# A change to a kernel

A Trainium2 kernel in raw Bass. Each change is traced through the code before it is run; then its result is given, and at the end why.

## The inputs

From the reference program:

~~~python
kernel_name = 'mk_macaron_d1_jaxref_r4_378d84'
~~~

The reference program's inputs, by name, type and shape:

~~~text
L0_attn_x: float32 [4, 1024, 256]
L0_attn_log_dt: float32 [256]
L0_attn_log_A_real: float32 [256, 32]
L0_attn_A_imag: float32 [256, 32]
L0_attn_C_real: float32 [256, 32]
L0_attn_C_imag: float32 [256, 32]
L0_attn_W: float32 [256, 256]
L0_attn_b: float32 [256]
L0_ffn_w1_w: float32 [1024, 256]
L0_ffn_w1_s: float32 [1024]
L0_ffn_w2_w: float32 [1024, 256]
L0_ffn_w2_s: float32 [1024]
L0_ffn_h1_w: float32 [1024, 1024]
L0_ffn_h1_s: float32 [1024]
L0_ffn_h2_w: float32 [1024, 1024]
L0_ffn_h2_s: float32 [1024]
L0_ffn_w3_w: float32 [256, 1024]
L0_ffn_w3_s: float32 [256]
~~~

## The kernel

This version passes the check below. Parts that the changes do not touch are left out, as marked.

~~~python
from contextlib import ExitStack
import concourse.bass as bass
import numpy as np
from concourse import mybir
ALU = mybir.AluOpType
ACT = mybir.ActivationFunctionType
F32 = mybir.dt.float32
F32R = mybir.dt.float32r
I32 = mybir.dt.int32
AX_X = mybir.AxisListType.X
P = 128
B, L, D, N2, HID = 4, 1024, 256, 32, 1024
TOK = L // 2
TILES = 2 * B
ALL = 2 * TILES
J = TOK // P
KD = D // P
KH = HID // P
# ... lines 19 to 25 left out
SEEDS = 10
EXPS = SEEDS // 2
NV, NU = 8, 4
PIECE = 16
PIECES = P // PIECE
SPAN = NU * NV
CHUNK = 2048
LINE = 512
WEIGHTS = (2 * KD + 2 * KH) * HID + KH * D
N_CHUNKS = WEIGHTS // CHUNK
# ... lines 36 to 41 stand in the diff
NEG = (3, 6, 7)
C_C, C_S, C_NCI, C_CD, C_SD = 0, 8, 16, 24, 25
C_M, C_N, C_H, C_RE, C_IM, C_NRE = 26, 27, 28, 30, 31, 32
C_C4, C_S4, C_CA, C_SA = 33, 34, 35, 37
N_SMALL = 39
# ... lines 47 to 73 left out
def at_u(T, k):
    return T * PER_U + k + 1
def at_gate(T, m):
# ... lines 77 to 82 stand in the diff
    return (T - 3) // 2 if T in (5, 7, 9, 11) else None
def second_of(T):
# ... lines 85 to 88 left out
    if T in (1, 2):
        return 13, 14
    if T in (3, 4):
# ... lines 92 to 98 left out
    if T in (1, 2):
# ... lines 100 to 107 left out
TABLES = {(2, 17): 0, (2, 19): 1, (2, 21): 2, (2, 23): 3, (3, 9): 4, (3, 11): 5, (3, 15): 6, (3, 17): 7}
FACTORS = {(2, 18): 0, (2, 20): 1, (2, 22): 2, (3, 8): 3, (3, 10): 4, (3, 14): 5, (3, 16): 6, (3, 18): 7}
MASKED = {(2, 19): 0, (2, 21): 1, (2, 23): 2, (3, 9): 3, (3, 11): 4, (3, 15): 5, (3, 17): 6, (3, 19): 7}
MULTIPLIED = {(2, 21): 0, (2, 23): 1, (3, 8): 2, (3, 11): 3, (3, 13): 4, (3, 17): 5, (3, 19): 6, (3, 21): 7}
def norm_calls():
    calls = [("early", 0), ("late", 0)]
    for T in range(ALL):
# ... lines 115 to 121 left out
def build(nc, a, out):
    ctx = ExitStack()
    with ctx:
        def sem(name):
            return ctx.enter_context(nc.semaphore(name))
        def scratch(name, shape):
            return nc.dram_tensor(name, shape, F32, kind="Internal").ap()
# ... lines 129 to 134 stand in the diff
        arena = ctx.enter_context(nc.sbuf_tensor("arena", [P, arena_bytes // 4], F32))
        base = (nc.sbuf_base - arena_bytes + 31) // 32 * 32
        size = lambda shape: 4 * int(np.prod(shape[1:]))
        def zone(start, *tensors):
            made = []
            for name, shape, *dt in tensors:
                made.append(nc.alloc_sbuf_tensor_at(name, shape, dt[0] if dt else F32, offset=base + start))
                start += (size(shape) + 31) // 32 * 32
            assert start <= arena_bytes - 32, (start, arena_bytes)
            return (*made, start)
        scales, small, single, LAST = zone(0, ("scales", [P, 4, KH]), ("small", [P, N_SMALL]), ("single", [P, 4]))
# ... lines 146 to 165 stand in the diff
        wtop, pair = hid_b_lo[:, KH - 1, 2:3], hid_b_lo[:, KH - 1, 0:2]
        zhi, zlo = hid_b_hi[:, 0:KD], hid_b_lo[:, 0:KD]
        zb, wb, fb, tt, ks, tables, stats, mv, vare, rstd, _ = zone(
# ... lines 169 to 175 left out
        par, _ = zone(TAB0, ("par", [P, 5, P]))
        tmp, ea, ek, er, et, _ = zone(
# ... lines 178 to 182 left out
        sn, cs, x12, _ = zone(ZS, ("sn", [P, SEEDS, P]), ("cs", [P, SEEDS, P]), ("x12", [P, 2, P]))
        assert _ <= TAB0
        xt, et1, et2, _ = zone(ZS, ("xt", [P, 2, P, NU]), ("et1", [P, P, NU]), ("et2", [P, P, NU]))
        gm, tab, gr, pt, _ = zone(ZS, ("gm", [P, PIECE, 2, SPAN]), ("tab", [P, 2, PIECE, SPAN]),
                                  ("gr", [P, PIECE, SPAN]), ("pt", [P, PIECE, SPAN]))
        assert _ <= TAB0
        ct, _ = zone(TAB0, ("ct", [P, 2, P, 3]))
        kt = zb[:, :, :].rearrange("p u d -> p (u d)").rearrange("p (g a r j) -> p a g r j", g=4, j=2, a=A8)
        ps = ctx.enter_context(nc.psum_tensor("ps", [P, 8, 512], F32))
# ... lines 192 to 195 left out
        s_placed, s_raw_d, s_raw, s_scales, s_ahead = (sem(n) for n in (
# ... lines 197 to 199 left out
        s_step, s_arg, s_fun, s_seed, s_copied, s_units, s_tabled, s_turned, s_factor, s_masked = (sem(n) for n in (
            "s_step", "s_arg", "s_fun", "s_seed", "s_copied", "s_units", "s_tabled", "s_turned", "s_factor", "s_masked"))
        s_tap, s_kev, s_kd, s_kt = (sem(n) for n in ("s_tap", "s_kev", "s_kd", "s_kt"))
        s_xg, s_xr, s_xst, s_z2st = (sem(n) for n in ("s_xg", "s_xr", "s_xst", "s_z2st"))
        s_bn, s_mv, s_stat, s_rstd, s_z, s_z2 = (sem(n) for n in ("s_bn", "s_mv", "s_stat", "s_rstd", "s_z", "s_z2"))
        s_half = sem("s_half")
        s_pair = sem("s_pair")
        s_zt, s_zhi, s_zlo, s_u, s_act, s_gate, s_ghi, s_glo, s_hi, s_split, s_o, s_upd, s_x = (sem(n) for n in (
            "s_zt", "s_zhi", "s_zlo", "s_u", "s_act", "s_gate", "s_ghi", "s_glo", "s_hi", "s_split", "s_o", "s_upd",
            "s_x"))
        s_zb, s_dv, s_r4, s_rb, s_ef, s_cpe, s_xe, s_ei, s_sce, s_uvp = (sem(n) for n in (
            "s_zb", "s_dv", "s_r4", "s_rb", "s_ef", "s_cpe", "s_xe", "s_ei", "s_sce", "s_uvp"))
        s_of, s_cpo, s_ab, s_oi, s_sco, s_inv, s_yt, s_tr, s_g, s_pj, s_x2, s_x2st = (sem(n) for n in (
            "s_of", "s_cpo", "s_ab", "s_oi", "s_sco", "s_inv", "s_yt", "s_tr", "s_g", "s_pj", "s_x2", "s_x2st"))
# ... lines 214 to 219 stand in the diff
        def turned(i):
            return ks[:, i % 2] if i < 6 else tt[:, :, :] if i == 6 else fb[:, 0:4]
        def bank(i, n=1):
            return ps[:, i:i + n, :].rearrange("p a b -> p (a b)")
        def units(i):
            return ps[:, i, :].rearrange("p (u d) -> p u d", u=2)
        def rows(dram, tile):
            return dram[tile * TOK:(tile + 1) * TOK, :].rearrange("(j p) d -> p j d", p=P)
        def chunk(c):
# ... lines 229 to 238 stand in the diff
                at -= n
        @block.sync
        def _(sp):
            def load_weights(first, last):
                for c in range(first, last):
                    sp.dma_start(raw(c), a["weights"][:, chunk(c)]).then_inc(s_w[c], 16)
# ... lines 245 to 248 left out
            for n, cols in enumerate(FIRST.values()):
                if n == 3:
                    sp.dma_start(scales[:, :, :], a["scales"]).then_inc(s_scales, 16)
                sp.dma_start(by_columns(raws)[:, :, cols], by_columns(a["weights"])[:, :, cols]).then_inc(s_first[n], 16)
# ... lines 253 to 259 left out
            with sp.If(sp.value_load(flag[0:1, 0:1], min_val=0, max_val=0xFFF * P) != 0):
                sp.dma_start(w_d, a["weights"]).then_inc(s_raw_d, 16)
                sp.wait_ge(s_raw_d, 16)
# ... lines 263 to 270 stand in the diff
            def store_x(T):
                sp.wait_ge(s_x, T + 1)
                sp.dma_start(rows(x1_d if T < TILES else out, T % TILES), xin[:, :, :]).then_inc(s_xst, 16)
            def source(T):
                return rows(a["x"] if T < TILES else x2_d, T % TILES)
            def load_next(T):
                if T + 1 < ALL:
# ... lines 278 to 280 left out
                    sp.dma_start(gz[:, :, :], source(T + 1)).then_inc(s_xg, 16)
# ... lines 282 to 313 left out
            def turn_taps():
# ... lines 315 to 318 left out
                for b in range(4):
                    home = zb[32 * b:32 * b + 32].rearrange("t u d -> t (u d)").rearrange("t (g f) -> t g f", g=4)
                    sp.dma_start(home, by_block[b]).then_inc(s_kt, 16)
            for T in range(ALL):
# ... lines 323 to 342 left out
                elif second:
# ... lines 344 to 351 left out
                    for g in range(2):
                        sp.dma_start(wb[:, g * J:(g + 1) * J], rows(x1_d, 2 * (second - 1) + g)).then_inc(s_xc, 16)
                    if T <= TILES:
                        load_residual(T)
                    if second < B:
# ... lines 357 to 362 stand in the diff
                sp.wait_ge(s_x, ALL + j)
                sp.dma_start(rows(out, TILES - 1)[:, j], xin[:, j]).then_inc(s_xst, 16)
            sp.wait_ge(s_xst, 16 * (ALL - 1 + J))
        @block.gpsimd
        def _(pool):
            G = nc.gpsimd
            G.memset(ones[:, :], 1.0)
            G.memset(expo[:, :], -0.5).then_inc(s_one, 1)
# ... lines 371 to 409 left out
        def _(act):
            A = nc.scalar.activation
            def hidden(T, k, func, scale):
                if k < KH:
                    act.wait_ge(s_half, at_gate(T, k))
                else:
                    act.wait_ge(s_u, at_u(T, k))
                if k < ACT_SLOTS:
                    if T:
                        act.wait_ge(s_split, at_split(T - 1, k + PER_U - ACT_SLOTS))
                elif k - ACT_SLOTS < KH:
                    act.wait_ge(s_gate, at_gate(T, k - ACT_SLOTS))
                else:
                    act.wait_ge(s_split, at_split(T, k - ACT_SLOTS))
                source = 2 * (k % 2) if k < KH else bank_of(T, k)
# ... lines 425 to 430 stand in the diff
            def z_high(T):
                act.wait_ge(s_zt, T)
                A(zhi.rearrange("p k n -> p (k n)"), bank(0, 2), ACT.Copy).then_inc(s_zhi, 1)
            def z_first():
                for j in range(J):
                    act.wait_ge(s_ztj, j + 1)
                    A(zf[:, :, j * P:(j + 1) * P], ps[:, j, 0:KD * P].rearrange("p (k t) -> p k t", k=KD),
                      ACT.Copy).then_inc(s_zfj, 1)
            def sines():
                act.wait_ge(s_arg, 3)
                A(sn[:, :], cs[:, :], ACT.Sin, scale=TWO_PI_DOWN).then_inc(s_fun, 1)
# ... lines 442 to 509 left out
            def spectral(T, k):
                first, second = first_of(T), second_of(T)
                if T == 3 and k == 21:
                    act.wait_ge(s_tap, PIECES)
                    sums = ps[:, 4:8, :].rearrange("p n c -> p (n c)").rearrange("p (f a b) -> p b a f", a=A8, b=4)
                    homes = wb[:, :, :].rearrange("p u d -> p (u d)").rearrange("p (b a f) -> p b a f", b=4, a=A8)
                    for b in range(4):
                        last = A(homes[:, b], sums[:, b], ACT.Copy)
                    last.then_inc(s_kev, 1)
                if T == 4:
                    if k == 15:
                        copy_even(0)
                    if k == 19:
                        copy_odd(0)
                    for i, after in enumerate((16, 16, 18, 19)):
                        if k == after:
                            finish_taps(i)
                if first and k == 14:
                    copy_even(first)
                if first and k == 20:
                    scale_even(first)
                if second and k == 14:
                    scale_odd(second)
                if second and k == 21:
                    gelus(second)
# ... lines 535 to 541 left out
            for T in range(ALL):
# ... lines 543 to 555 left out
                load_table(ACT.Gelu)
                if T == 0:
# ... lines 558 to 566 stand in the diff
                if T == 4:
                    for i in (4, 5, 6, 7):
# ... lines 569 to 572 left out
        def _(dve):
# ... lines 574 to 630 left out
            def prepare(T, k):
# ... lines 632 to 700 left out
                if (T, k) in ((1, 21), (2, 8)):
                    part = 2 - T
# ... lines 703 to 722 left out
                if T == 2 and k == 16:
                    dve.wait_ge(s_turned, 1)
                    V.scalar_tensor_tensor(ure[:, 0], ure[:, 0], col(C_IM), xt[:, 0], ALU.mult, ALU.add)
                    step(V.scalar_tensor_tensor(uim[:, 0], uim[:, 0], col(C_IM), xt[:, 1], ALU.mult, ALU.add))
                if (T, k) in TABLES:
                    make_table(TABLES[T, k])
                if (T, k) in FACTORS:
                    make_factors(FACTORS[T, k])
            def lift(i):
                return x12[:, i].unsqueeze(2).to_broadcast([P, P, NU])
            def powers_product(out_, n, x, y, i):
                q = slice(n * PIECE, (n + 1) * PIECE)
                wide = [P, PIECE, NU, NV]
                out_, extra = (t.rearrange("p q (u v) -> p q u v", v=NV) for t in (out_, pt[:, :, :]))
                for to, u, v in ((out_, x, vre), (extra, y, vim)):
                    last = V.tensor_tensor(to, u[:, i, q].unsqueeze(3).to_broadcast(wide),
                                           v[:, i, q].unsqueeze(2).to_broadcast(wide), ALU.mult)
                step(last)
                return V.tensor_tensor(out_, out_, extra, ALU.add)
            def make_table(n):
                if n >= 2:
                    dve.wait_ge(s_tap, n - 1)
                step(powers_product(tab[:, n % 2], n, uim, ure, 0))
            def make_factors(n):
                if n:
                    dve.wait_ge(s_masked, n)
                powers_product(gr[:, :, :], n, ure, uim, 1).then_inc(s_factor, 1)
# ... lines 750 to 1051 left out
            def weigh_bits():
                done = N_CHUNKS - 1
# ... lines 1054 to 1057 left out
                part = low[:, 0:CHUNK // 4]
# ... lines 1059 to 1062 left out
            def gate(T, m):
# ... lines 1064 to 1069 left out
                V.scalar_tensor_tensor(gated[:, m % 2], bank(2 * (m % 2) + 1), scales[:, 1, m:m + 1],
                                       act_o[:, m % ACT_SLOTS], ALU.mult, ALU.mult).then_inc(s_gate, 1)
            def gated_low(T, m):
                dve.wait_ge(s_ghi, at_gate(T, m))
                V.tensor_tensor(hid_a_lo[:, m], gated[:, m % 2], hid_a_hi[:, m].bitcast(F32),
                                ALU.subtract).then_inc(s_glo, 1)
            def split(T, k):
                hi, lo = (hid_b_hi, hid_b_lo) if k < 2 * KH else (hid_a_hi, hid_a_lo)
                source = act_o[:, k % ACT_SLOTS]
                dve.wait_ge(s_act, at_u(T, k))
# ... lines 1080 to 1085 stand in the diff
                                zhi.rearrange("p k n -> p (k n)").bitcast(F32), ALU.subtract).then_inc(s_zlo, 1)
            V.memset(act_o[:, 0], 0.0).then_inc(s_blank, 1)
            dve.wait_ge(s_one, 1)
            V.tensor_copy(pair, ones[:, :].to_broadcast([P, 2])).then_inc(s_pair, 1)
# ... lines 1090 to 1096 left out
            for T in range(ALL):
# ... lines 1098 to 1108 left out
                if T == 0:
                    for c in (8, 9, 10):
                        check_weights(c)
                    weigh_bits()
                    first_exponents()
# ... lines 1114 to 1124 stand in the diff
                    turn(6)
                    turn(7)
# ... lines 1127 to 1149 left out
        def _(pe):
            MM = nc.tensor.matmul
# ... lines 1152 to 1179 left out
            def first_products():
                pe.wait_ge(s_first[0], 16)
                for half in range(2):
                    pe.wait_ge(s_zfj, 2 * half + 2)
                    at = slice(half * 2 * P, (half + 1) * 2 * P)
# ... lines 1185 to 1188 left out
                last.then_inc(s_u, 1)
            def layer_one(T, m, dt):
                if T == 0 and m in FIRST:
                    pe.wait_ge(s_first[list(FIRST).index(m)], 16)
# ... lines 1193 to 1198 stand in the diff
                else:
                    pe.wait_ge(s_act, at_u(T, m - 2))
                cols, o = slice(m * P, (m + 1) * P), 2 * (m % 2)
                z_parts = (zhi, zlo) if T else (zf[:, :, :],)
                product(bank(o), w1 if T else first(0), cols, z_parts, KD, dt).then_inc(s_half, 1)
                if m >= 2:
# ... lines 1205 to 1217 stand in the diff
                if k == 2 * KH:
                    ready = lambda kk: pe.wait_ge(s_split, at_split(T, KH + kk))
                weight, cols, source = of_hidden(k)
                product(bank(bank_of(T, k)), weight, cols, source, KH, dt, ready).then_inc(s_u, 1)
            def sum_bits():
                pe.wait_ge(s_pair, 1)
                pe.wait_ge(s_wmax, 1)
                MM(ps[0:1, 4, 0:2], wtop, pair, start=True, stop=True).then_inc(s_wsum, 1)
            def hidden_ahead(k):
                if k < KH + 4:
# ... lines 1228 to 1236 stand in the diff
                    MM(bank(bank_of(0, k)), weight[:, kk, cols], hi[:, kk], start=kk == 0, stop=False)
                    if kk < KH - 1:
                        MM(bank(bank_of(0, k)), weight[:, kk, cols], lo[:, kk], start=False, stop=False)
# ... lines 1240 to 1271 stand in the diff
                    r, g = divmod(n * PIECE + i, 4)
                    width = 2 * SPAN
                    at = r % 8 * width
                    last = MM(ps[SPAN * g:SPAN * (g + 1), 4 + r // 8, at:at + width], tab[:, n % 2, i],
                              gm[:, i].rearrange("p j a -> p (j a)"), start=True, stop=True)
                last.then_inc(s_tap, 1)
# ... lines 1278 to 1284 left out
            def flat(x):
# ... lines 1286 to 1341 left out
            def spectral(T, k):
                first, second = first_of(T), second_of(T)
                if T == 4 and k == 0:
                    mirror_taps()
                if T == 4 and k == 14:
                    forward_even(0)
                if T == 4 and k == 19:
                    forward_odd(0)
                if first and k == 14:
                    forward_even(first)
                if first and k == 20:
                    inverse_even(first)
                if second and k == 15:
# ... lines 1355 to 1373 stand in the diff
                        project(second_of(T))
                    if T + 1 < ALL:
# ... lines 1376 to 1382 stand in the diff
            first_products()
            for m in range(1, KH):
                layer_one(0, m, F32)
            for k in range(KH, KH + AHEAD):
                hidden_ahead(k)
            pe.wait_ge(s_flag, 1)
            long_weights = pe.value_load(flag[0:1, 0:1], min_val=0, max_val=0xFFF * P)
# ... lines 1390 to 1401 stand in the diff
         "s4d": (P, 5, P), "proj": (P, KD, D), "bias": (P, D), "tables": (P, 6, P),
         "small": (P, N_SMALL), "ident": (P, P), "flip": (P, P)}
def blocks(m):
    return m.reshape(-1, P, m.shape[-1]).transpose(1, 0, 2)
def kernel(**inputs):
# ... lines 1407 to 1410 left out
    s = lambda n: g["L0_attn_" + n]
# ... lines 1412 to 1417 stand in the diff
    ldt = np.broadcast_to(s("log_dt")[:, None], (D, N2))
    lay["s4d"] = np.stack([rows_(m) for m in (ldt, s("log_A_real"), s("A_imag"), s("C_real"), s("C_imag"))], 1)
    lay["proj"] = blocks(s("W").T)
    lay["bias"] = np.broadcast_to(s("b"), (P, D))
    for name, m in shape_constants().items():
        lay[name] = m.astype(np.float32)
    nc = _bacc.Bacc("TRN2", target_bir_lowering=False, num_devices=1)
    arrays, a = {}, {}
    for name, shape in NAMES.items():
# ... lines 1427 to 1432 left out
    back = np.empty(L, np.int64)
    back[order] = np.arange(L)
    return y[:, back]
~~~

## The check

Each version is built for the chip and then run in the instruction-level simulator with its race detector on. The run must end, and the outputs must be finite and agree with the reference within bounds. A version can fail by a data race, a semaphore race, a deadlock, NaN or inf, wrong values, a read of memory that it has not written, or a refusal by the build. The simulator fills memory that was never written with NaN and refuses most reads of bytes that still belong to an earlier tile. The race detector takes semaphore waits and drains, with what follows from them, as order. Queue order serves between TensorE's matmuls and transposes, except in the row-tile case below; on another engine it does not order a compute instruction's write after an earlier compute instruction's read, whatever the distance. It also counts as data races, when nothing orders them, two engines on one PSUM bank and 32-partition quadrant, reads included; two matmuls from different row tiles of one tiling mode into one bank and quadrant; and two Pool instructions in which different Q7 cores both read or both write the same 16 partitions, the cores being counted from each operand's start partition. A wait on an engine's compute instruction covers its earlier compute instructions. Most reads of SBUF or PSUM bytes last written under another tensor's name are refused, padding included.

## Change 1, to the kernel above

~~~diff
--- before.py
+++ after.py
@@ -36,6 +36,10 @@
 AHEAD = 5
 FIRST = {0: slice(0, 128), 1: slice(128, 256), 2: slice(256, 512), 4: slice(512, 1024)}
 WARM_UP = (512, 512, 256)
+SEVEN_FROM = 2
+HALF = TOK // 2
+NEAR, FAR = slice(0, HALF), slice(HALF, TOK)
+FRONT_CHUNKS = 6
 PER_U = 3 * KH
 ACT_SLOTS = 3
 FREQ = (0, 4, 2, 6, 1, 5, 3, 7)
@@ -77,6 +81,14 @@
     return T * KH + m + 1
 def at_split(T, k):
     return T * 2 * KH + (k - KH) + 1
+def seven(T):
+    return T >= SEVEN_FROM
+def rounds(T):
+    return T - SEVEN_FROM + 1
+def at_pair(T, q):
+    return (T - SEVEN_FROM) * 4 + q + 1
+def at_block_pair(T, g):
+    return (T - SEVEN_FROM) * 2 + g + 1
 def bank_of(T, k):
     return {KH + 4: 5, KH + 5: 6}.get(k, k % 4) if T == 0 else k % 4
 def first_of(T):
@@ -129,6 +141,7 @@
         x1_d, x2_d = scratch("x1_d", (TILES * TOK, D)), scratch("x2_d", (TILES * TOK, D))
         z2_d = scratch("z2_d", (TILES * TOK, D))
         w_d = scratch("w_d", (P, WEIGHTS))
+        s_d = scratch("s_d", (P, 4, CHUNK))
         k_d = scratch("k_d", (P, 8, 4, D))
         t_d = scratch("t_d", (P, 8 * D))
         arena_bytes = (nc.sbuf_usable_end - nc.sbuf_base - 64) // 32 * 32
@@ -146,20 +159,30 @@
         LAST += (LINE - 64 - base - LAST) % LINE
         w3, FRONT = zone(LAST, ("w3", [P, KH, D], F32R))
         raw_3, _ = zone(LAST, ("raw_3", [P, KH * D]))
-        flag, expo, FRONT = zone(FRONT, ("flag", [P, 1], I32), ("expo", [P, J]))
+        flags, expo, FRONT = zone(FRONT, ("flags", [P, 2], I32), ("expo", [P, J]))
+        flag, flag_2 = flags[:, 0:1], flags[:, 1:2]
         assert (base + FRONT) % LINE == 0
         w1, w2, h1, h2, W0 = zone(FRONT, ("w1", [P, KD, HID], F32R), ("w2", [P, KD, HID], F32R),
-                                  ("h1", [P, KH, HID], F32R), ("h2", [P, KH, HID], F32R))
+                                  ("h1", [P, KH, KH, P], F32R), ("h2", [P, KH, HID], F32R))
+        front, at_hs = zone(FRONT, ("front", [P, 3, 2, 4, HALF], F32R))
+        front_f, _ = zone(FRONT, ("front_f", [P, 3, 2, 4, HALF]))
+        hs, _ = zone(at_hs, ("hs", [P, 3, 4, TOK], F32R))
         raws, _ = zone(FRONT, ("raws", [P, WEIGHTS - KH * D]))
         assert _ == W0
         s3, ident, flip, X0 = zone(W0, ("s3", [P, D]), ("ident", [P, P]), ("flip", [P, P]))
         assert (base + X0) % LINE == 0
-        count, warm, ones = (single[:, i:i + 1] for i in range(3))
+        count, warm, ones, top = (single[:, i:i + 1] for i in range(4))
         hid_a_hi, hid_a_lo, hid_b_hi, hid_b_lo, xin, act_o, gz, Z0 = zone(
             X0, ("hid_a_hi", [P, KH, TOK], F32R), ("hid_a_lo", [P, KH, TOK], F32R),
             ("hid_b_hi", [P, KH, TOK], F32R), ("hid_b_lo", [P, KH, TOK], F32R),
             ("xin", [P, J, D]), ("act_o", [P, ACT_SLOTS, TOK]), ("gz", [P, J, D]))
         HB = X0 + 2 * 4 * KH * TOK
+        back, _ = zone(X0 + 4 * KH * TOK * 2, ("back", [P, 4, 2, 4, HALF], F32R))
+        back_f, _ = zone(X0 + 4 * KH * TOK * 2, ("back_f", [P, 4, 2, 4, HALF]))
+        fifth, _ = zone(X0 + 4 * KH * TOK, ("fifth", [P, KH, TOK]))
+        fifth = fifth[:, KH - 2:, FAR]
+        B11, T2, T4 = range(3)
+        B22, B21, T1, T3 = range(4)
         zf, low, _ = zone(HB, ("zf", [P, KD, TOK]), ("low", [P, CHUNK], I32))
         assert _ <= HB + 4 * KH * TOK
         gated = gz[:, :, :].rearrange("p j d -> p (j d)").rearrange("p (m n) -> p m n", m=2)
@@ -214,6 +237,15 @@
         s_prod, s_pre, s_preo, s_wt, s_xc, s_bias = (sem(n) for n in (
             "s_prod", "s_pre", "s_preo", "s_wt", "s_xc", "s_bias"))
         s_mir, s_l1k, s_turn, s_kfin = (sem(n) for n in ("s_mir", "s_l1k", "s_turn", "s_kfin"))
+        s_front, s_rw, s_spare, s_top, s_topsum, s_flag_2, s_s3home = (sem(n) for n in (
+            "s_front", "s_rw", "s_spare", "s_top", "s_topsum", "s_flag_2", "s_s3home"))
+        s_rh = [sem(f"s_rh{n}") for n in range(4)]
+        s_sum_st = [sem(f"s_sum_st{n}") for n in range(4)]
+        s_sum_ld = [sem(f"s_sum_ld{n}") for n in range(3)]
+        s_hi_a, s_lo_a, s_t1, s_t2, s_t4, s_hi_b, s_hi_t, s_lo_t, s_hi_u, s_lo_u = (sem(n) for n in (
+            "s_hi_a", "s_lo_a", "s_t1", "s_t2", "s_t4", "s_hi_b", "s_hi_t", "s_lo_t", "s_hi_u", "s_lo_u"))
+        s_p1, s_p1c, s_p5, s_p5c, s_p6, s_sum1, s_sum2, s_chi = (sem(n) for n in (
+            "s_p1", "s_p1c", "s_p5", "s_p5c", "s_p6", "s_sum1", "s_sum2", "s_chi"))
         s_ksl = [sem("s_ksl0"), sem("s_ksl1")]
         s_kst = [sem("s_kst0"), sem("s_kst1")]
         block = ctx.enter_context(nc.Block())
@@ -229,10 +261,17 @@
             return slice(c * CHUNK, (c + 1) * CHUNK)
         def raw(c):
             return raws[:, chunk(c)] if c < N_CHUNKS - 1 else raw_3[:, :]
+        h2_raw = raws[:, (2 * KD + KH) * HID:].rearrange("p (k n) -> p k n", n=HID)
+        A11, A12 = h2_raw[:, 0::2, 0:TOK], h2_raw[:, 1::2, 0:TOK]
+        A21, A22 = h2_raw[:, 0::2, TOK:], h2_raw[:, 1::2, TOK:]
+        def stage(i):
+            return raw(i).rearrange("p (k n) -> p k n", k=4)
+        def flat_of(t):
+            return t.rearrange("p k n -> p (k n)") if len(t.shape) == 3 else t.rearrange("p m k n -> p (m k n)")
         def place(c):
             at = c * CHUNK
-            for t in (w1, w2, h1, h2, w3):
-                flat = t[:, :, :].rearrange("p k n -> p (k n)")
+            for t in (w1[:, :, :], w2[:, :, :], h1[:, :, :, :], h2[:, :, :], w3[:, :, :]):
+                flat = flat_of(t)
                 n = flat.shape[1]
                 if at < n:
                     return flat[:, at:at + CHUNK]
@@ -263,8 +302,8 @@
                 sp.wait_ge(s_placed, N_CHUNKS)
                 sp.wait_ge(s_ahead, AHEAD)
                 at = 0
-                for t in (w1, w2, h1, h2, w3):
-                    flat = t[:, :, :].rearrange("p k n -> p (k n)")
+                for t in (w1[:, :, :], w2[:, :, :], h1[:, :, :, :], h2[:, :, :], w3[:, :, :]):
+                    flat = flat_of(t)
                     sp.dma_start(flat.bitcast(F32), w_d[:, at:at + flat.shape[1]]).then_inc(s_raw, 16)
                     at += flat.shape[1]
                 sp.wait_ge(s_raw, 16 * 5)
@@ -357,6 +396,9 @@
                         load_batch(second + 1)
                 else:
                     load_residual(T)
+                if T == SEVEN_FROM - 2:
+                    for c in range(FRONT_CHUNKS):
+                        sp.dma_start(w_d[:, chunk(c)], a["weights"][:, chunk(c)]).then_inc(s_front, 16)
                 if T == 3:
                     turn_taps()
             for j in range(J):
@@ -425,6 +467,80 @@
                 A(act_o[:, k % ACT_SLOTS], bank(source), func, scale=scale).then_inc(s_act, 1)
             def load_table(func):
                 A(warm[:, :], scales[:, 0, 0:1], func)
+            def issue(home, source, done):
+                act.dma_start(home.bitcast(F32), source).then_inc(done, 16)
+            def store_sums(k):
+                if k in (11, 12, 15, 18):
+                    n = (11, 12, 15, 18).index(k)
+                    act.wait_ge(s_spare, (1, 2, 4, 6)[n])
+                    act.dma_start(s_d[:, n], raw((0, 1, 1, 1)[n])).then_inc(s_sum_st[n], 16)
+                if k == 21:
+                    act.wait_ge(s_top, 1)
+                    act.wait_ge(s_front, 16 * FRONT_CHUNKS)
+                    issue(flat_of(w1[:, :, :]), w_d[:, chunk(0)], s_rw)
+                    issue(flat_of(w2[:, :, :]), w_d[:, chunk(1)], s_rw)
+            def third_sum():
+                act.wait_ge(s_u, at_u(SEVEN_FROM - 1, PER_U - 1))
+                act.wait_ge(s_sum_st[3], 16)
+                issue(h2[:, 0::2, TOK:], s_d[:, 3].rearrange("p (k n) -> p k n", k=4), s_s3home)
+            def load_sum(i):
+                if i == 0:
+                    for n in range(3):
+                        act.wait_ge(s_sum_st[n], 16)
+                issue(hs[:, i].rearrange("p k n -> p (k n)"), s_d[:, i], s_sum_ld[i])
+            def reload_h1(n):
+                issue(h1[:, 2 * n:2 * n + 2].rearrange("p m k n -> p (m k n)"), w_d[:, chunk(2 + n)], s_rh[n])
+            def operands_high(T, k):
+                q, slot = (k - KH) // 2, act_o[:, k % ACT_SLOTS]
+                act.wait_ge(s_act, at_u(T, k))
+                if k % 2 == 0:
+                    A(front[:, B11, 0, q], slot[:, FAR], ACT.Copy).then_inc(s_hi_a, 1)
+                else:
+                    A(back[:, B22:B21 + 1, 0, q], slot.rearrange("p (h t) -> p h t", h=2), ACT.Copy).then_inc(s_hi_b, 1)
+                    act.wait_ge(s_split, at_split(T, k - 1))
+                    A(back[:, T1:T3 + 1, 0, q], back_f[:, T1:T3 + 1, 1, q], ACT.Copy).then_inc(s_hi_t, 1)
+                    act.wait_ge(s_t4, at_pair(T, q))
+                    A(front[:, T2:T4 + 1, 0, q], front_f[:, T2:T4 + 1, 1, q], ACT.Copy).then_inc(s_hi_u, 1)
+                if k == KH + 3:
+                    load_sum(0)
+                if k == KH + 5:
+                    load_sum(1)
+                if k == KH + 7:
+                    load_sum(2)
+            def copy_first_product(T, g):
+                act.wait_ge(s_p1, at_block_pair(T, g))
+                A(bank(3), bank(0), ACT.Copy).then_inc(s_p1c, 1)
+                if g and T + 1 < ALL:
+                    issue(flat_of(w1[:, :, :]), w_d[:, chunk(0)], s_rw)
+            def copy_fifth_product(T, g):
+                act.wait_ge(s_p5, at_block_pair(T, g))
+                A(fifth, bank(1).rearrange("p (m t) -> p m t", m=2), ACT.Copy).then_inc(s_p5c, 1)
+            def quadrant(T, k):
+                g, c = divmod(k - 2 * KH, 4)
+                if c == 0:
+                    copy_first_product(T, g)
+                    copy_fifth_product(T, g)
+                first, tokens = 2 * g + (0, 4, 0, 4)[c], (FAR, NEAR, NEAR, FAR)[c]
+                act.wait_ge(s_u, at_u(T, k))
+                if c == 1:
+                    act.wait_ge(s_sum2, at_block_pair(T, g))
+                act.wait_ge(s_split, at_split(T, k - ACT_SLOTS))
+                slot = act_o[:, k % ACT_SLOTS].rearrange("p (m t) -> p m t", m=2)
+                for i in range(2):
+                    last = A(slot[:, i], bank(c)[:, i * HALF:(i + 1) * HALF], ACT.Gelu,
+                             scale=scales[:, 3, first + i:first + i + 1])
+                last.then_inc(s_act, 1)
+                act.wait_ge(s_act, at_u(T, k))
+                A(hid_a_hi[:, first:first + 2, tokens], slot, ACT.Copy).then_inc(s_chi, 1)
+                if g and T + 1 < ALL:
+                    if c == 0:
+                        issue(flat_of(w2[:, :, :]), w_d[:, chunk(1)], s_rw)
+                        reload_h1(1)
+                        reload_h1(2)
+                    if c == 2:
+                        reload_h1(3)
+                    if c == 3:
+                        reload_h1(0)
             def gated_high(T, m):
                 act.wait_ge(s_gate, at_gate(T, m))
                 A(hid_a_hi[:, m], gated[:, m % 2], ACT.Copy).then_inc(s_ghi, 1)
@@ -558,9 +674,18 @@
                     act.wait_ge(s_arg, 1)
                     A(et[:, 0:2], er[:, 0:2], ACT.Tanh, scale=0.5).then_inc(s_fun, 1)
                 for k in range(KH, PER_U):
-                    hidden(T, k, ACT.Gelu, scales[:, k // KH + 1, k % KH:k % KH + 1])
+                    if k >= 2 * KH and seven(T):
+                        quadrant(T, k)
+                    else:
+                        hidden(T, k, ACT.Gelu, scales[:, k // KH + 1, k % KH:k % KH + 1])
+                    if k < 2 * KH and seven(T):
+                        operands_high(T, k)
+                    if T == SEVEN_FROM - 1:
+                        store_sums(k)
                     prepare(T, k)
                     spectral(T, k)
+                if T == SEVEN_FROM - 1:
+                    third_sum()
                 load_table(ACT.Silu)
                 if T + 1 < ALL:
                     z_high(T + 1)
@@ -1080,6 +1205,90 @@
                 V.tensor_copy(hi[:, k % KH], source).then_inc(s_hi, 1)
                 dve.wait_ge(s_hi, at_split(T, k))
                 V.tensor_tensor(lo[:, k % KH], source, hi[:, k % KH].bitcast(F32), ALU.subtract).then_inc(s_split, 1)
+            def even_block(T, k):
+                q, slot = (k - KH) // 2, act_o[:, k % ACT_SLOTS]
+                dve.wait_ge(s_act, at_u(T, k))
+                V.tensor_tensor(back_f[:, T1, 1, q], slot[:, NEAR], slot[:, FAR], ALU.subtract).then_inc(s_t1, 1)
+                dve.wait_ge(s_hi_a, at_pair(T, q))
+                V.tensor_tensor(front[:, B11, 1, q], slot[:, FAR], front[:, B11, 0, q].bitcast(F32),
+                                ALU.subtract).then_inc(s_lo_a, 1)
+            def odd_block(T, k):
+                q, n = (k - KH) // 2, at_pair(T, (k - KH) // 2)
+                even, slot = act_o[:, (k - 1) % ACT_SLOTS], act_o[:, k % ACT_SLOTS]
+                dve.wait_ge(s_act, at_u(T, k))
+                V.tensor_tensor(back_f[:, T3, 1, q], slot[:, NEAR], even[:, NEAR], ALU.subtract).then_inc(s_split, 1)
+                dve.wait_ge(s_t1, n)
+                V.tensor_tensor(front_f[:, T2, 1, q], slot[:, NEAR], back_f[:, T1, 1, q], ALU.subtract).then_inc(s_t2, 1)
+                dve.wait_ge(s_t2, n)
+                V.tensor_tensor(front_f[:, T4, 1, q], slot[:, FAR], front_f[:, T2, 1, q], ALU.subtract).then_inc(s_t4, 1)
+                dve.wait_ge(s_hi_t, n)
+                V.tensor_tensor(back[:, T1:T3 + 1, 1, q], back_f[:, T1:T3 + 1, 1, q],
+                                back[:, T1:T3 + 1, 0, q].bitcast(F32), ALU.subtract).then_inc(s_lo_t, 1)
+                dve.wait_ge(s_hi_u, n)
+                V.tensor_tensor(front[:, T2:T4 + 1, 1, q], front_f[:, T2:T4 + 1, 1, q],
+                                front[:, T2:T4 + 1, 0, q].bitcast(F32), ALU.subtract).then_inc(s_lo_u, 1)
+                dve.wait_ge(s_hi_b, n)
+                V.tensor_tensor(back[:, B22:B21 + 1, 1, q], slot.rearrange("p (h t) -> p h t", h=2),
+                                back[:, B22:B21 + 1, 0, q].bitcast(F32), ALU.subtract).then_inc(s_split, 1)
+            def both_of(i):
+                return bank(i).rearrange("p (m t) -> p m t", m=2)
+            def first_sum(T, g):
+                dve.wait_ge(s_p6, at_block_pair(T, g))
+                if g:
+                    dve.wait_ge(s_act, at_u(T, 2 * KH + 2))
+                dve.wait_ge(s_p5c, at_block_pair(T, g))
+                V.tensor_tensor(both_of(2), both_of(3), fifth, ALU.add).then_inc(s_sum1, 1)
+            def second_sum(T, g):
+                dve.wait_ge(s_u, at_u(T, 2 * KH + 4 * g + 1))
+                V.tensor_tensor(both_of(1), both_of(3), fifth, ALU.add).then_inc(s_sum2, 1)
+            def quadrant_low(T, k):
+                g, c = divmod(k - 2 * KH, 4)
+                first, tokens = 2 * g + (0, 4, 0, 4)[c], (FAR, NEAR, NEAR, FAR)[c]
+                dve.wait_ge(s_chi, (T - SEVEN_FROM) * KH + k - 2 * KH + 1)
+                V.tensor_tensor(hid_a_lo[:, first:first + 2, tokens],
+                                act_o[:, k % ACT_SLOTS].rearrange("p (m t) -> p m t", m=2),
+                                hid_a_hi[:, first:first + 2, tokens].bitcast(F32), ALU.subtract).then_inc(s_split, 1)
+            def sums_of_weights(k):
+                bits, part = raw(0).bitcast(I32), raw(1).bitcast(I32)
+                if k == 10:
+                    V.tensor_tensor(stage(0), A21, A22, ALU.add).then_inc(s_spare, 1)
+                if k == 11:
+                    dve.wait_ge(s_spare, 1)
+                    V.tensor_tensor(stage(1), stage(0), A11, ALU.subtract).then_inc(s_spare, 1)
+                if k == 13:
+                    dve.wait_ge(s_spare, 2)
+                    dve.wait_ge(s_sum_st[0], 16)
+                    V.tensor_tensor(bits, bits, part, ALU.bitwise_or).then_inc(s_spare, 1)
+                if k == 14:
+                    dve.wait_ge(s_spare, 3)
+                    dve.wait_ge(s_sum_st[1], 16)
+                    V.tensor_tensor(stage(1), A12, stage(1), ALU.subtract).then_inc(s_spare, 1)
+                if k == 16:
+                    dve.wait_ge(s_spare, 4)
+                    V.tensor_tensor(bits, bits, part, ALU.bitwise_or).then_inc(s_spare, 1)
+                if k == 17:
+                    dve.wait_ge(s_spare, 5)
+                    dve.wait_ge(s_sum_st[2], 16)
+                    V.tensor_tensor(stage(1), A11, A21, ALU.subtract).then_inc(s_spare, 1)
+                if k == 18:
+                    dve.wait_ge(s_spare, 6)
+                    V.tensor_tensor(bits, bits, part, ALU.bitwise_or).then_inc(s_spare, 1)
+                if k in (19, 20):
+                    n = CHUNK >> (k - 18)
+                    dve.wait_ge(s_spare, k - 12)
+                    V.tensor_tensor(bits[:, 0:n], bits[:, 0:n], bits[:, n:2 * n], ALU.bitwise_or).then_inc(s_spare, 1)
+                if k == 20:
+                    few = bits[:, 0:CHUNK // 4]
+                    dve.wait_ge(s_spare, 9)
+                    V.tensor_scalar(few, few, 0xFFF, None, ALU.bitwise_and).then_inc(s_spare, 1)
+                    dve.wait_ge(s_spare, 10)
+                    dve.wait_ge(s_sum_st[3], 16)
+                    V.tensor_reduce(top, few, AX_X, ALU.max).then_inc(s_top, 1)
+            def second_flag():
+                dve.wait_ge(s_topsum, 1)
+                V.tensor_copy(flag_2[0:1, :], ps[0:1, 4, 0:1]).then_inc(s_spare, 1)
+                dve.wait_ge(s_spare, 11)
+                V.tensor_tensor(flag_2[0:1, :], flag_2[0:1, :], flag[0:1, :], ALU.add).then_inc(s_flag_2, 1)
             def z_low(T):
                 dve.wait_ge(s_zhi, T)
                 V.tensor_tensor(zlo.rearrange("p k n -> p (k n)"), bank(0, 2),
@@ -1114,11 +1323,35 @@
                     dve.wait_ge(s_wsum, 1)
                     V.tensor_copy(flag[0:1, :], ps[0:1, 4, 0:1]).then_inc(s_flag, 1)
                     first_inverses()
-                for k in range(KH, PER_U):
-                    split(T, k)
+                def beside(k):
+                    if T == SEVEN_FROM - 1:
+                        sums_of_weights(k)
                     prepare(T, k)
                     spectral(T, k)
                     norms(T, k)
+                for k in range(KH, 2 * KH if seven(T) else PER_U):
+                    if not seven(T):
+                        split(T, k)
+                    elif k % 2 == 0:
+                        even_block(T, k)
+                    else:
+                        odd_block(T, k)
+                    if T == SEVEN_FROM and k == KH + 5:
+                        second_flag()
+                    beside(k)
+                if seven(T):
+                    for g in range(2):
+                        k = 2 * KH + 4 * g
+                        beside(k)
+                        first_sum(T, g)
+                        beside(k + 1)
+                        second_sum(T, g)
+                        quadrant_low(T, k)
+                        quadrant_low(T, k + 1)
+                        beside(k + 2)
+                        quadrant_low(T, k + 2)
+                        beside(k + 3)
+                        quadrant_low(T, k + 3)
                 if T + 1 < ALL:
                     z_low(T + 1)
                 if T == 4:
@@ -1193,6 +1426,8 @@
                 if m == 0:
                     pe.wait_ge(s_zhi, T)
                     pe.wait_ge(s_zlo, T)
+                    if seven(T):
+                        pe.wait_ge(s_rw, 32 * rounds(T))
                 elif m == 1:
                     if T:
                         pe.wait_ge(s_upd, T)
@@ -1205,13 +1440,16 @@
                     pe.wait_ge(s_gate, at_gate(T, m - 2))
                 product(bank(o + 1), w2 if T else first(1), cols, z_parts, KD, dt).then_inc(s_u, 1)
             def of_hidden(k):
-                weight, source = (h1, (hid_a_hi, hid_a_lo)) if k < 2 * KH else (h2, (hid_b_hi, hid_b_lo))
-                return weight, slice(k % KH * P, (k % KH + 1) * P), source
+                if k < 2 * KH:
+                    return h1[:, k - KH], slice(0, P), (hid_a_hi, hid_a_lo)
+                return h2, slice(k % KH * P, (k % KH + 1) * P), (hid_b_hi, hid_b_lo)
             def hidden(T, k, dt):
                 if k < KH + 4:
                     pe.wait_ge(s_gate, at_gate(T, KH - 2 + (k - KH) // 2))
                 elif T or k >= KH + 6:
                     pe.wait_ge(s_act, at_u(T, k - 4))
+                if T > SEVEN_FROM and k % 2 == 0 and k < 2 * KH:
+                    pe.wait_ge(s_rh[(k - KH) // 2], 16 * (T - SEVEN_FROM))
                 ready = None
                 if k == KH:
                     ready = lambda kk: pe.wait_ge(s_glo, at_gate(T, kk))
@@ -1228,9 +1466,9 @@
                     pe.wait_ge(s_gate, at_gate(0, KH - 2 + (k - KH) // 2))
                 weight, cols, (hi, lo) = of_hidden(k)
                 for kk in range(KH):
+                    if kk == 0 and k % 2 == 0:
+                        pe.wait_ge(s_placed, (k - KH) // 2 + 1)
                     if k == KH:
-                        if kk % 2 == 0:
-                            pe.wait_ge(s_placed, kk // 2 + 1)
                         pe.wait_ge(s_glo, at_gate(0, kk))
                     if k == KH + AHEAD - 1 and kk == KH // 2:
                         sum_bits()
@@ -1240,32 +1478,81 @@
             def hidden_end(k, done):
                 weight, cols, (hi, lo) = of_hidden(k)
                 MM(bank(bank_of(0, k)), weight[:, KH - 1, cols], lo[:, KH - 1], start=False, stop=True).then_inc(done, 1)
+            def order_of_blocks(T, j):
+                return (0, 1, 4, 5, 6, 7, 2, 3) if seven(T) and j < 2 else range(KH)
+            def block_ready(T, j, k):
+                if not seven(T):
+                    pe.wait_ge(s_split, at_split(T, 2 * KH + k))
+                elif k % 2 == 0:
+                    quadrant = 4 * (k % 4 // 2) + ((2, 1) if j < 2 else (0, 3))[k // 4]
+                    pe.wait_ge(s_split, at_split(T, 2 * KH + quadrant))
             def layer_three(T, dt):
                 for j in range(J):
                     if j % 2 == 0:
                         pe.wait_ge(s_act, at_u(T, PER_U - 2 + j // 2))
                     o = ps[:, 2 + j // 2, (j % 2) * D:(j % 2 + 1) * D]
-                    for k in range(KH):
-                        if j == 0:
-                            pe.wait_ge(s_split, at_split(T, 2 * KH + k))
+                    for n, k in enumerate(order_of_blocks(T, j)):
+                        if j == 0 or j == 2 and seven(T):
+                            block_ready(T, j, k)
                         for i, part in enumerate((hid_a_hi, hid_a_lo)):
                             last = MM(o, part[:, k, j * P:(j + 1) * P].bitcast(dt), w3[:, k].bitcast(dt),
-                                      start=(k == 0 and i == 0), stop=(k == KH - 1 and i == 1))
+                                      start=(n == 0 and i == 0), stop=(n == KH - 1 and i == 1))
                 last.then_inc(s_o, 1)
+            def square_product(o, weight, operand, begin, dt, ready=None):
+                for q in range(4):
+                    if ready:
+                        ready(q)
+                    for i in range(2):
+                        for part in range(2):
+                            last = MM(bank(o)[:, i * HALF:(i + 1) * HALF], weight(q, i).bitcast(dt),
+                                      operand[:, part, q].bitcast(dt), start=begin and q == i == part == 0,
+                                      stop=q == 3 and part == 1, skip_group_check=True)
+                return last
+            def seven_products(T, g, dt):
+                n = at_block_pair(T, g)
+                at = lambda low, i: slice(low * TOK + (2 * g + i) * P, low * TOK + (2 * g + i + 1) * P)
+                even = lambda low: lambda q, i: h2[:, 2 * q, at(low, i)]
+                odd = lambda low: lambda q, i: h2[:, 2 * q + 1, at(low, i)]
+                summed = lambda s: lambda q, i: hs[:, s, q, at(0, i)]
+                k = 2 * KH + 4 * g
+                def since(done):
+                    return (lambda q: pe.wait_ge(done, at_pair(T, q))) if g == 0 else None
+                spectral(T, k)
+                pe.wait_ge(s_act, at_u(T, KH + 4) if g == 0 else at_u(T, 2 * KH))
+                square_product(0, even(0), front[:, B11], True, dt, since(s_lo_a)).then_inc(s_p1, 1)
+                pe.wait_ge(s_act, at_u(T, KH + 5) if g == 0 else at_u(T, 2 * KH + 1))
+                if g == 0:
+                    pe.wait_ge(s_sum_ld[0], 16 * rounds(T))
+                square_product(1, summed(0), back[:, T1], True, dt, since(s_lo_t)).then_inc(s_p5, 1)
+                pe.wait_ge(s_p1c, n)
+                if g == 0:
+                    pe.wait_ge(s_sum_ld[1], 16 * rounds(T))
+                square_product(3, summed(1), front[:, T2], False, dt, since(s_lo_u)).then_inc(s_p6, 1)
+                spectral(T, k + 1)
+                square_product(0, odd(0), back[:, B21], False, dt,
+                               (lambda q: pe.wait_ge(s_split, at_split(T, KH + 2 * q + 1))) if g == 0 else None
+                               ).then_inc(s_u, 1)
+                pe.wait_ge(s_sum1, n)
+                if T == SEVEN_FROM and g == 0:
+                    pe.wait_ge(s_s3home, 16)
+                square_product(3, even(1), back[:, T3], False, dt).then_inc(s_u, 1)
+                spectral(T, k + 2)
+                if g == 0:
+                    pe.wait_ge(s_sum_ld[2], 16 * rounds(T))
+                square_product(2, summed(2), back[:, B22], False, dt).then_inc(s_u, 1)
+                spectral(T, k + 3)
+                pe.wait_ge(s_sum2, n)
+                square_product(3, odd(1), front[:, T4], False, dt).then_inc(s_u, 1)
             def layer_three_last(dt):
                 T = ALL - 1
                 pe.wait_ge(s_x2, B)
-                def steps_of(j, first, last_):
-                    for k in range(first, last_):
-                        pe.wait_ge(s_split, at_split(T, 2 * KH + k))
+                for j in range(J):
+                    for n, k in enumerate(order_of_blocks(T, j)):
+                        block_ready(T, j, k)
                         for i, part in enumerate((hid_a_hi, hid_a_lo)):
                             last = MM(ps[:, 4 + j, 0:D], part[:, k, j * P:(j + 1) * P].bitcast(dt), w3[:, k].bitcast(dt),
-                                      start=(k == 0 and i == 0), stop=(k == KH - 1 and i == 1))
-                    return last
-                for j in range(2):
-                    steps_of(j, 0, KH - 1)
-                for j in range(J):
-                    steps_of(j, KH - 1 if j < 2 else 0, KH).then_inc(s_o, 1)
+                                      start=(n == 0 and i == 0), stop=(n == KH - 1 and i == 1))
+                    last.then_inc(s_o, 1)
             def multiply_taps(n):
                 pe.wait_ge(s_masked, n + 1)
                 for i in range(PIECE):
@@ -1355,19 +1642,37 @@
                     inverse_odd(second)
                 if second and k == 22:
                     transpose_y(second)
-            def feed_forward(dt, made):
-                for T in range(ALL):
-                    if T:
-                        for m in range(KH):
-                            spectral(T, m)
-                            layer_one(T, m, dt)
-                    for k in range(KH if T else KH + made, PER_U):
-                        if T == 0 and k == 2 * KH:
+            def two_layers(T, dt, made=0):
+                if T:
+                    for m in range(KH):
+                        spectral(T, m)
+                        layer_one(T, m, dt)
+                for k in range(KH + made, 2 * KH):
+                    if (T, k) in MULTIPLIED:
+                        multiply_taps(MULTIPLIED[T, k])
+                    spectral(T, k)
+                    hidden(T, k, dt)
+                    if T == SEVEN_FROM and k == KH + 4:
+                        pe.wait_ge(s_top, 1)
+                        MM(ps[0:1, 4, 0:1], top, ones, start=True, stop=True).then_inc(s_topsum, 1)
+            def feed_forward(tiles, dt, made=0, from_=0):
+                for T in tiles:
+                    if T != from_:
+                        two_layers(T, dt, made if T == 0 else 0)
+                    if seven(T):
+                        for g in range(2):
+                            for k in range(2 * KH + 4 * g, 2 * KH + 4 * g + 4):
+                                if (T, k) in MULTIPLIED:
+                                    multiply_taps(MULTIPLIED[T, k])
+                            seven_products(T, g, dt)
+                    else:
+                        if T == 0:
                             pe.wait_ge(s_placed, N_CHUNKS)
-                        if (T, k) in MULTIPLIED:
-                            multiply_taps(MULTIPLIED[T, k])
-                        spectral(T, k)
-                        hidden(T, k, dt)
+                        for k in range(2 * KH, PER_U):
+                            if (T, k) in MULTIPLIED:
+                                multiply_taps(MULTIPLIED[T, k])
+                            spectral(T, k)
+                            hidden(T, k, dt)
                     if first_of(T):
                         forward_odd(first_of(T))
                     if second_of(T):
@@ -1376,7 +1681,8 @@
                         pe.wait_ge(s_act, at_u(T, PER_U - 3))
                         transpose_z(T + 1)
                         layer_three(T, dt)
-                layer_three_last(dt)
+                    else:
+                        layer_three_last(dt)
             warm_up()
             pe.wait_ge(s_ident, 16)
             transpose_first()
@@ -1390,12 +1696,20 @@
             with pe.If(long_weights == 0):
                 for k in range(KH, KH + AHEAD):
                     hidden_end(k, s_u)
-                feed_forward(F32R, AHEAD)
+                feed_forward(range(SEVEN_FROM), F32R, AHEAD, from_=None)
+                two_layers(SEVEN_FROM, F32R)
             with pe.Else():
                 for k in range(KH, KH + AHEAD):
                     hidden_end(k, s_ahead)
                 pe.wait_ge(s_raw, 16 * 5)
-                feed_forward(F32, 0)
+                feed_forward(range(SEVEN_FROM), F32, from_=None)
+                two_layers(SEVEN_FROM, F32)
+            pe.wait_ge(s_flag_2, 1)
+            long_sums = pe.value_load(flag_2[0:1, 0:1], min_val=0, max_val=2 * 0xFFF * P)
+            with pe.If(long_sums == 0):
+                feed_forward(range(SEVEN_FROM, ALL), F32R, from_=SEVEN_FROM)
+            with pe.Else():
+                feed_forward(range(SEVEN_FROM, ALL), F32, from_=SEVEN_FROM)
 def spectrum_at(i):
     return slice(2 * i, 2 * i + 2) if i < 4 else slice(2 * (i - 4), 2 * (i - 4) + 2)
 NAMES = {"x": (TILES * TOK, D), "weights": (P, WEIGHTS), "scales": (P, 4, KH), "w3_s": (P, D),
@@ -1412,6 +1726,9 @@
     order = np.concatenate(groups())
     lay = {"x": s("x")[:, order].reshape(TILES * TOK, D)}
     lay["weights"] = np.concatenate([blocks(f(n).T).reshape(P, -1) for n in ("w1_w", "w2_w", "h1_w", "h2_w", "w3_w")], 1)
+    at = 2 * KD * HID
+    squares = lay["weights"][:, at:at + KH * HID].reshape(P, KH, KH, P).transpose(0, 2, 1, 3)
+    lay["weights"][:, at:at + KH * HID] = squares.reshape(P, -1)
     lay["scales"] = np.stack([f(n).reshape(KH, P).T for n in ("w1_s", "w2_s", "h1_s", "h2_s")], 1)
     lay["w3_s"] = np.broadcast_to(f("w3_s"), (P, D))
     rows_ = lambda m: np.broadcast_to(m.reshape(2, 1, P, N2).transpose(0, 1, 3, 2), (2, 2, N2, P)).reshape(P, P)
~~~

### Trace

1. Hunks in order.
   - Constants and helpers: `SEVEN_FROM`, `NEAR`/`FAR`, `rounds`, `at_pair`, `at_block_pair`.
   - DRAM `s_d`; `flags`; h1 reshaped to [P, 8, 8, 128].
   - Zones `front`/`front_f`/`hs` over w1, w2, h1; `back`/`back_f` over hid_b; `fifth` in hid_a_lo.
   - 36 semaphores; views `A11`..`A22`, `stage`, `flat_of`.
   - SP: six chunks to `w_d` at T=0.
   - ACT: sum stores, reloads, operand copies, `quadrant`.
   - DVE: differences, bank 1 and 2 sums, weight sums, second flag, new loop order.
   - PE: new `s_placed` waits, `seven_products` in banks 0-3, layer three order, taps per group, second `If`.
   - Host: h1 stored block-major.

2. Is the seven-product algebra right? With column 1 = FAR and column 2 = NEAR: T1 = B12-B11, T2 = B22-T1, T3 = B22-B12, and the code's T4 is B21-T2, the negated form. S1 = A21+A22, S2 = S1-A11, S4 = A12-S2, S3 = A11-A21. Bank 0 = P1+P2 = C11. Bank 3 = P1+P6, then +P7, then A22(B21-T2), giving C21. Bank 2 = U2+P5+P3 = C12. Bank 1 = U3+P5 = C22. `(0, 4, 0, 4)[c]` and `(FAR, NEAR, NEAR, FAR)[c]` match them, so no wrong value comes from here.

3. Do the matmuls without `start` add to engine-written banks? The Trainium skill's PSUM page says ScalarE and VectorE writes leave `has_written` alone, and a matmul adds where the bit is set. Hidden k=14 and k=15 wrote all 512 columns of banks 2 and 3, so the bits are set. In bank 0 the first 256-column product clears the bank and the second half overwrites. This holds.

4. Do the overlays fit? w1+w2+h1 = 8192+8192+32768 = 49152 bytes; front 24576 + hs 24576 = 49152. B11 lies on w1, T2 on w2, T4 on h1 blocks 0-1, and hs[0..2] on blocks 2-3, 4-5, 6-7. `load_sum(0)` comes after s_act of k=11, when blocks 2-3 are finished. Reloads: w1 after g=1's `s_p1`, w2 and hs[0], hs[1] after s_u of k=20, hs[2] after k=22, T4 after k=23. Each follows its last product. `s_rw` at T=2 is 32 and at T=3 is 64, matching `32 * rounds(T)`.

5. Does the weight-sum chain count? s_spare: k=10→1, 11→2, 13→3, 14→4, 16→5, 17→6, 18→7, 19→8, 20→9 and 10; second flag 11. `dve.wait_ge(s_spare, k - 12)` gives 7 and 8. Stores wait for 1, 2, 4, 6. Overwrites of stages wait for `s_sum_st`. The counts agree.

6. Are the PSUM banks ordered? P1 waits for ACT of k=12 or 16, P5 for k=13 or 17. `s_p1c` precedes P6 and P2; `s_sum1` precedes P7; `s_sum2` precedes P4. `first_sum` waits `s_p5c`, an ACT instruction after the reads of banks 2 and 3. `fifth` is rewritten at g=1 after ACT has waited `s_sum2` of g=0. All are closed.

7. `s_placed`: formerly k=8 waited for 1 to 4. Now `hidden_ahead` covers k=8..12 and waits 1, 2, 3. Hidden(0, 14) reads h1 block 6, in the fourth placed chunk, with printed waits `s_act` at k=10 and `s_flag` only. Whether these imply placement 4 depends on which engine places; those lines are left out. This stays a possible race.

8. `h2_raw` reads the bytes of h2 under the name `raws` at T=1, k=10. The placing lines are left out, but `place(c)` returns a view of h2. If the placement writes there under h2's name, this read would be refused. It is another open risk.

9. Can PE reach the products after the regrouped taps? For T=2, g=1 the loop over k=20..23 meets `(2, 21): 0` and `(2, 23): 1`, so PE runs `multiply_taps(0)` and `multiply_taps(1)` before `seven_products(2, 1)`. `multiply_taps(1)` begins with `pe.wait_ge(s_masked, 2)`.

10. Who supplies masked piece 1? Table MASKED gives `(2, 21): 1`, a step keyed by tile and k. Factors 1 come at (2, 20), in `beside(20)`, before the DVE blocks. For the mask at k=21 there are two in-order programs with such steps.
    - ACT: `quadrant(2, 20)` comes before `prepare(2, 21)`. It waits for `s_p1` of g=1, which PE posts only after both taps.
    - DVE: `beside(k + 1)` for k=20 follows `first_sum(T, 1)`, which waits for `s_p6` of g=1, also after the taps.

    On either engine PE waits for masked 2, and the mask step waits for PE.

11. Was this closed before? The old loop ran taps 1 immediately before hidden(2, 23), after s_u of k=20, 21 and 22, so ACT and DVE could pass k=21. The move removed that interleaving.

12. Does T=3 repeat it? g=0 holds `(3, 17): 5` and `(3, 19): 6`; tap 6 needs masked 7, keyed `(3, 17): 6`. ACT's `quadrant(3, 16)` and DVE's `first_sum(3, 0)` both need g=0 products. The same cycle stands. Only a Pool program that masks from `s_factor` would escape; the mask code is left out, but the (T, k) key with a one-step lag behind FACTORS points to an engine that walks the k loop.

13. The remaining places: `act_o` slots follow `at_split` with two increments per pair and one per quadrant, in order. Layer three's `block_ready` picks quadrants 2, 1, 5, 6 for NEAR and 0, 3, 4, 7 for FAR, consistent with the writers. The flag matmul in bank 4 at (2, 12) is read by DVE at k=13, before factors 0 at (2, 18), so tap 0 is ordered after it.

14. Weighing: the cycle of steps 9-12 would hold on every schedule if the mask step runs in the k loop. Steps 7 and 8 would be met earlier but rest on unseen lines to a greater degree. The forecast is that the run will stop in tile 2's second group, with PE waiting for `s_masked` 2 and ACT for `s_p1`.

Verdict before the run: it deadlocks (chance of passing: 30 in 100).

### Result

The version read memory that it had not written, or went out of bounds.

~~~text
RuntimeError: Attempt to read data for sbuf tensor raws_63 (id: 21) accessed memory that's potentially conflicting with
  - h2_59 (line 154, 
~~~

## Trying a fix

Step 8 found this fault. The reader named `raws_63` (id 21) is the view `h2_raw`; the conflicting allocation is `h2_59`, whose line 154 belongs to it, and the message is cut there. All of `A11` to `A22` need `h2`'s own name.

~~~diff
--- before.py
+++ after.py
@@ -262,5 +262,5 @@
         def raw(c):
             return raws[:, chunk(c)] if c < N_CHUNKS - 1 else raw_3[:, :]
-        h2_raw = raws[:, (2 * KD + KH) * HID:].rearrange("p (k n) -> p k n", n=HID)
+        h2_raw = h2[:, :, :].bitcast(F32)
         A11, A12 = h2_raw[:, 0::2, 0:TOK], h2_raw[:, 1::2, 0:TOK]
         A21, A22 = h2_raw[:, 0::2, TOK:], h2_raw[:, 1::2, TOK:]
~~~

The view keeps the same bytes, shape and strides, so all four quadrants read what was placed or reloaded under `h2`. The stages are written and read as `raws`, so they need no change. The larger risk is the fault that this one hid: `multiply_taps(1)` waits for `s_masked` 2 before the second group's products, which likely deadlocks if the mask step walks the k loop. The fourth placement is another open order. Chance of passing: 33 in 100.

The patched version failed with a data race.

~~~text
RaceCondition: Single-core race (core 0)
WRITE(pt_108) without proper synchronization with prior op READ(pt_108) which is DVE instruction #375, but this WRITE is only synchronized with DVE instructions through #374.
Prior Instruction I-4019 : DVE TensorTensor wait:S[s_step]>=73 out=[dt.float32@gr_107_set:[[512, 128], [1, 512]]] in=[dt.float32@gr_107_set:[[512, 128], [1, 512]], dt.float32@pt_108_set:[[512, 128], [1, 512]]] op=AluOpType.add  update:S[s_factor]++1
Current Instruction I-4023 : DVE TensorTensor out=[dt.float32@pt_108_set:[[512, 128], [1, 512]]] in=[dt.float32@ure_97_set+64:[[1024, 128], [1, 64], [0, 8]], dt.float32@vim_96_set+128:[[2048, 128], [8, 16], [0, 4], [1, 8]]] op=AluOpType.mult  update:S[s_step]++1
~~~

### A second try, on top of the first

The first cause is gone; a second fault shows. I-4019, DVE #375, adds `pt` into `gr` and raises `s_factor`: `make_factors(0)` at (2, 18). I-4023 writes `pt` from `ure` at 64 and `vim` at 128: `make_table(1)` at (2, 19). DVE order stops at #374. Formerly `split` waited for `s_hi` between them; `quadrant_low` only waits for ACT's `s_chi`. (2, 21), (2, 23) and (3, 17) lack it too. Table n follows n factors, so a wait for `s_factor` n inside `make_table` serves all. The loop behind steps 9 to 12 is likely next: grouped taps wait for masks that, on ACT or DVE, need the group's products. Taps therefore return to their own k inside `seven_products`.

~~~diff
--- before.py
+++ after.py
@@ -866,4 +866,6 @@
                 return V.tensor_tensor(out_, out_, extra, ALU.add)
             def make_table(n):
+                if n:
+                    dve.wait_ge(s_factor, n)
                 if n >= 2:
                     dve.wait_ge(s_tap, n - 1)
@@ -1518,5 +1520,9 @@
                 def since(done):
                     return (lambda q: pe.wait_ge(done, at_pair(T, q))) if g == 0 else None
-                spectral(T, k)
+                def taps_and_spectral(at_k):
+                    if (T, at_k) in MULTIPLIED:
+                        multiply_taps(MULTIPLIED[T, at_k])
+                    spectral(T, at_k)
+                taps_and_spectral(k)
                 pe.wait_ge(s_act, at_u(T, KH + 4) if g == 0 else at_u(T, 2 * KH))
                 square_product(0, even(0), front[:, B11], True, dt, since(s_lo_a)).then_inc(s_p1, 1)
@@ -1529,5 +1535,5 @@
                     pe.wait_ge(s_sum_ld[1], 16 * rounds(T))
                 square_product(3, summed(1), front[:, T2], False, dt, since(s_lo_u)).then_inc(s_p6, 1)
-                spectral(T, k + 1)
+                taps_and_spectral(k + 1)
                 square_product(0, odd(0), back[:, B21], False, dt,
                                (lambda q: pe.wait_ge(s_split, at_split(T, KH + 2 * q + 1))) if g == 0 else None
@@ -1537,9 +1543,9 @@
                     pe.wait_ge(s_s3home, 16)
                 square_product(3, even(1), back[:, T3], False, dt).then_inc(s_u, 1)
-                spectral(T, k + 2)
+                taps_and_spectral(k + 2)
                 if g == 0:
                     pe.wait_ge(s_sum_ld[2], 16 * rounds(T))
                 square_product(2, summed(2), back[:, B22], False, dt).then_inc(s_u, 1)
-                spectral(T, k + 3)
+                taps_and_spectral(k + 3)
                 pe.wait_ge(s_sum2, n)
                 square_product(3, odd(1), front[:, T4], False, dt).then_inc(s_u, 1)
@@ -1662,7 +1668,4 @@
                     if seven(T):
                         for g in range(2):
-                            for k in range(2 * KH + 4 * g, 2 * KH + 4 * g + 4):
-                                if (T, k) in MULTIPLIED:
-                                    multiply_taps(MULTIPLIED[T, k])
                             seven_products(T, g, dt)
                     else:
~~~

Waiting for `s_factor` n covers the last read of `pt` before each table. Taps 0 now follow `s_p6`, and taps 1 follow `s_u` of k=21 and 22, so the mask keyed (2, 21) can run first; taps 5 and 6 repeat this in tile 3. Taps use banks 4 to 7, clear of the products. No new count arises. Left-out DVE steps that relied on waits in `split` remain the main risk. Chance of passing: 62 in 100.

The patched version passed the check.

The run confirms both cures together: the `h2` name and the order on `pt`. The patched version was not run on a chip. The moved taps rest on a guess at the left-out mask code and, tested with the wait, are not proven needed. "(2, 21), (2, 23) and (3, 17) lack it too" is too wide for the version then run: at (2, 21) and (3, 17) `first_sum` waited for `s_p6`, behind taps whose masks likely follow factors 1 and 6. Once the taps move, it holds.

## Why change 1 failed

The first deciding rule is the check's: most reads of bytes last written under another tensor's name are refused, this one among them. `place(c)` and PE's use of `h2` in tile 0 print that name, and before the change nothing printed read h2's placed bytes as `raws`. Only the checker objects: both views give the same bytes, and placement is ordered before this read through PE's wait, its later `s_u` and ACT's `s_act`. No chip run was made.

The second rule is the check's too: on an engine other than TensorE, queue order does not order a compute instruction's write after an earlier compute instruction's read, whatever the distance. A wait on a later compute instruction of that engine covers the earlier compute instructions, and `split`'s own wait for `s_hi` gave this before each table of tiles 2 and 3. Before tables 4 to 6, at (3, 9), (3, 11) and (3, 15), `odd_block` still gives it through its wait for `s_t2`. Before table 1, at (2, 19), nothing gives it any longer.

The trace in hindsight. Step 8 had the first fault and left it conditional: "If the placement writes there under h2's name". `place(c)` and PE's reads of `h2` are printed and already settle the name. Step 14 then set it aside as resting on unseen lines "to a greater degree", although it comes at T=1, before the supposed stop in tile 2.

Step 5 looked at DVE's order with itself for the weight sums alone; no step asked what orders its writes of `pt` after its own reads. The race comes at (2, 19), before the supposed stop too: replacing `split` by `quadrant_low` called for a check of what its waits had covered.

Steps 10 and 12 assumed that the mask step runs in ACT's or DVE's k loop; its code is left out. The printed DVE work does not close a cycle by itself: `beside(20)` issues factors 1 before `first_sum(2, 1)`, and factors 6, at (3, 16), come before `first_sum(3, 0)`. No run tested the forecast hang, since both failing runs stopped earlier and the patched version puts the taps back at their own k.

Step 7's possible race is not borne out: the patched version keeps the new `s_placed` waits unchanged and passed.

To carry over. When a change reads overlaid SBUF through a new view, find the name under which those bytes were last written before the first such read; equal addresses and sound semaphores do not satisfy this checker. When it replaces a routine, list what that routine's waits on its own engine had covered for the scratch tiles around it.
